# A change to a kernel

A Trainium2 kernel in raw Bass. Each change is traced through the code before it is run; then its result is given, and at the end why.

## The inputs

From the reference program:

~~~python
kernel_name = 'mk_recurrent_d1_jaxref_r4_e008f3'
_drawn_inputs = setup_inputs
def setup_inputs(seed: int=0):
    np.random.seed(seed)
    _w = jnp.asarray
    def _L0_attn_setup():
        import jax, jax.numpy as jnp
        import numpy as np
        D_MODEL = 256
        N_STATE = 256
        def _ssm_scan(A, B_x):
            a = jnp.broadcast_to(A, B_x.shape)
            def combine(c1, c2):
                a1, b1 = c1
                a2, b2 = c2
                return (a1 * a2, a2 * b1 + b2)
            _, h = jax.lax.associative_scan(combine, (a, B_x), axis=1)
            return h
        key = jax.random.key(seed)
        k_x, k_A, k_Bw, k_Bb, k_Cw, k_Cb = jax.random.split(key, 6)
        x = jax.random.normal(k_x, (8, 512, D_MODEL), dtype=jnp.float32)
        log_A = jax.random.normal(k_A, (N_STATE,), dtype=jnp.float32) * 0.1 - 1.0
        bnd_B = 1.0 / np.sqrt(D_MODEL)
        B_w = jax.random.uniform(k_Bw, (N_STATE, D_MODEL), minval=-bnd_B, maxval=bnd_B, dtype=jnp.float32)
        B_b = jax.random.uniform(k_Bb, (N_STATE,), minval=-bnd_B, maxval=bnd_B, dtype=jnp.float32)
        bnd_C = 1.0 / np.sqrt(N_STATE)
        C_w = jax.random.uniform(k_Cw, (D_MODEL, N_STATE), minval=-bnd_C, maxval=bnd_C, dtype=jnp.float32)
        C_b = jax.random.uniform(k_Cb, (D_MODEL,), minval=-bnd_C, maxval=bnd_C, dtype=jnp.float32)
        return {'x': x, 'log_A': log_A, 'B_w': B_w, 'B_b': B_b, 'C_w': C_w, 'C_b': C_b}
    _L0_attn_in = _L0_attn_setup()
    def _L0_ffn_setup():
        import jax, jax.numpy as jnp
        import numpy as np
        B, S, H, I, E, TOP_K = (1, 512, 256, 512, 8, 2)
        key = jax.random.key(seed)
        ks = jax.random.split(key, 6)
        x = jax.random.normal(ks[0], (B, S, H), dtype=jnp.float32)
        Wr = jax.random.normal(ks[1], (H, E), dtype=jnp.float32) * (1.0 / np.sqrt(H))
        br = jnp.zeros((E,), dtype=jnp.float32)
        W1 = jax.random.normal(ks[2], (E, H, I), dtype=jnp.float32) * (1.0 / np.sqrt(H))
        W3 = jax.random.normal(ks[3], (E, H, I), dtype=jnp.float32) * (1.0 / np.sqrt(H))
        W2 = jax.random.normal(ks[4], (E, I, H), dtype=jnp.float32) * (1.0 / np.sqrt(I))
        return {'x': x, 'Wr': Wr, 'br': br, 'W1': W1, 'W3': W3, 'W2': W2}
    _L0_ffn_in = _L0_ffn_setup()
    _d = {'L0_attn_x': _L0_attn_in['x'], 'L0_attn_log_A': _L0_attn_in['log_A'], 'L0_attn_B_w': _L0_attn_in['B_w'], 'L0_attn_B_b': _L0_attn_in['B_b'], 'L0_attn_C_w': _L0_attn_in['C_w'], 'L0_attn_C_b': _L0_attn_in['C_b'], 'L0_ffn_Wr': _L0_ffn_in['Wr'], 'L0_ffn_br': _L0_ffn_in['br'], 'L0_ffn_W1': _L0_ffn_in['W1'], 'L0_ffn_W3': _L0_ffn_in['W3'], 'L0_ffn_W2': _L0_ffn_in['W2']}
    _x0 = _d['L0_attn_x']
    _d['L0_attn_x'] = jax.random.normal(jax.random.fold_in(jax.random.key(seed), 1), (8, 1024, 256), dtype=_x0.dtype)
    del _x0
    return _d
def setup_inputs(seed=0):
    import zlib
    import numpy as np
    out = dict(_drawn_inputs(seed))
    spreads = {'L0_ffn_br': (0.0, 0.293)}
    factors = {'L0_attn_log_A': 64.0, 'L0_attn_B_b': 8.0, 'L0_attn_C_b': 6.491}
    for name, (base, spread) in spreads.items():
        noise = np.random.default_rng([zlib.crc32(name.encode()), seed]).standard_normal(out[name].shape)
        drawn = base * np.exp(spread * noise) if base else spread * noise
        out[name] = jnp.asarray(drawn.astype(out[name].dtype))
    for name, factor in factors.items():
        out[name] = (out[name] * factor).astype(out[name].dtype)
    return out
~~~

## The kernel

This version passes the check below. Parts that the changes do not touch are left out, as marked.

~~~python
from contextlib import ExitStack, contextmanager
import concourse.bass as bass
from concourse import mybir
P = 128
BATCH, SEQ, D = 8, 1024, 256
E, I = 8, 512
N_STATE = 256
EPS = 1e-5
T = BATCH * SEQ
TILES = T // P
CT = 4
CHUNKS = TILES // CT
CW = CT * P
KD = D // P
ROW = D + 2
KI = I // P
KN = N_STATE // P
TW = 2 * P
EXP_TILES = 2 * T // TW + E - 1
SLOT_TILES = EXP_TILES * TW // P
SLOTS = SLOT_TILES * P
PAIRS = 2 * TILES
W_COLS = 2 * KD * I + KI * D
W3_AT, W2_AT = KD * I, 2 * KD * I
W_PARTS = ((0, KD * I), (W3_AT, KD * I), (W2_AT, KI * D))
LO_AT = W2_AT
LN_GROUPS = ((0, 2), (2, 4), (4, 8), (8, 12), (12, 14), (14, 16))
LN_GROUP = [n for n, (a, b) in enumerate(LN_GROUPS) for c in range(a, b)]
XN_HOME = CHUNKS - 2
# ... lines 30 to 42 stand in the diff
        yield n * step + start
def build(nc, x, log_A, B_w, B_b, C_w, C_b, Wr, br, W1, W3, W2, out):
    f32, f32r, bf16, i32 = mybir.dt.float32, mybir.dt.float32r, mybir.dt.bfloat16, mybir.dt.int32
    ALU, ACT, AX = mybir.AluOpType, mybir.ActivationFunctionType, mybir.AxisListType
    x_v = x.rearrange("b (j p) d -> p (b j) d", p=P)
    out_v = out.rearrange("b (j p) d -> p (b j) d", p=P)
    xn_rows = nc.dram_tensor("xn_rows", [T + TW, ROW], f32).ap()
    xn_v = xn_rows[0:T, 0:D].rearrange("(j p) d -> p j d", p=P)
    weights_v = xn_rows[0:T, D:ROW].rearrange("(j p) k -> p j k", p=P)
    y_rows = nc.dram_tensor("y_rows", [T + TW, D], f32).ap()
    y_v = y_rows[0:T, :].rearrange("(j p) d -> p j d", p=P)
    ctx = ExitStack()
    with ctx:
        def sb(name, shape, dt, where=ctx):
            return where.enter_context(nc.sbuf_tensor(name, shape, dt))
        def sem(name):
            return ctx.enter_context(nc.semaphore(name))
        x_sb = sb("x_sb", [P, TILES, D], f32)
        h_sb = sb("h_sb", [P, BATCH * KN * SEQ], f32)
        ident = sb("ident", [P, P], f32)
        token_idx = sb("token_idx", [P, SLOT_TILES], i32)
        choice_of = sb("choice_of", [P, SLOT_TILES], f32)
        new_expert = sb("new_expert", [P, EXP_TILES], i32)
        weights = sb("weights", [P, TILES, 2], f32)
        A_sb = sb("A_sb", [P, KN], f32)
        Bb_sb = sb("Bb_sb", [P, KN], f32)
        with ExitStack() as head:
            xnT = sb("xnT", [P, CHUNKS, KD, CW], f32, head)
            scratch = sb("scratch", [P, 2 * CT * D], f32, head)
            BwT = sb("BwT", [P, KD, N_STATE], f32, head)
            Wr_sb = sb("Wr_sb", [P, KD, E], f32, head)
            Wr_q = sb("Wr_q", [P, KD, Q], f32, head)
            stats = sb("stats", [P, 4, CT, 6], f32, head)
            meanvar = sb("meanvar", [P, CHUNKS, CT, 2], f32, head)
            rstd = sb("rstd", [P, CHUNKS, CT], f32, head)
# ... lines 78 to 86 stand in the diff
            xg = sb("xg", [P, XG_RING, 2, ROW], f32, mid)
            xh = sb("xh", [P, KD * TW], f32r, mid)
            xl = sb("xl", [P, KD * TW], f32r, mid)
            hbuf = sb("hbuf", [P, KI * TW], f32, mid)
            hh = sb("hh", [P, 2, KI * TW], f32r, mid)
            hl = sb("hl", [P, 2, KI * TW], f32r, mid)
            y_sb = sb("y_sb", [P, Y_RING, 2, D], f32, mid)
            y_low = sb("y_low", [P, 2, D], f32, mid)
            w_slot = sb("w_slot", [P, SLOT_TILES], f32, mid)
        with ExitStack() as tail:
            Cw_raw = sb("Cw_raw", [P, KD, N_STATE], f32, tail)
            Cb_raw = sb("Cb_raw", [P, D], f32, tail)
            CwT = sb("CwT", [P, KN * D], f32, tail)
            Cb_rows = sb("Cb_rows", [P, 2 * D], f32r, tail)
            Cb_hi = sb("Cb_hi", [P, D], f32r, tail)
            pick = sb("pick", [P, P], f32r, tail)
            pad_to_weights = sb("pad_to_weights", [P, W_COLS - 2 * KN * D - 4 * D - P], f32, tail)
            yy = sb("yy", [P, CHUNKS, CT * D], f32, tail)
        del pad_to_weights
# ... lines 106 to 112 stand in the diff
            at = cursor[0]
            cursor[0] += cols
            assert cursor[0] <= BATCH * KN * SEQ
            v = h_sb[:, at:at + cols]
            return v if dt == f32 else v.bitcast(dt)
        Bw_raw = xnT[:, CHUNKS - 1, 0, :].rearrange("p (k d) -> p k d", k=KN)
# ... lines 119 to 141 stand in the diff
        bank = [ctx.enter_context(nc.psum_tensor(f"bank{n}", [P, 512], f32)) for n in range(8)]
        ps_logitsT, ps_logits = bank[6], (bank[4], bank[5], bank[7], bank[6])
        ps_rank, ps_count = bank[5], bank[6]
        ps_edges, ps_hist, ps_cum, ps_val = bank[7], bank[5], bank[6], bank[7]
        ps_gate, ps_up, ps_xT, ps_y = (bank[0], bank[1]), (bank[2], bank[3]), bank[4], (bank[5], bank[7])
        x_loaded = [sem(f"x_loaded{c}") for c in range(CHUNKS)]
        small_loaded = sem("small_loaded")
        bw_loaded = sem("bw_loaded")
        xn_stored = [sem(f"xn_stored{b}") for b in range(BATCH)]
        consts_ready = sem("consts_ready")
        pool_step = sem("pool_step")
        A_ready = sem("A_ready")
        BwT_psum, BwT_ready = sem("BwT_psum"), sem("BwT_ready")
        stats_ready, meanvar_ready, root_ready, rstd_ready = sem("stats_ready"), sem("meanvar_ready"), sem("root_ready"), sem("rstd_ready")
        xn_dve_ready, xn_pool_ready, xn_act_ready = sem("xn_dve_ready"), sem("xn_pool_ready"), sem("xn_act_ready")
        xnT_psum, xnT_ready, router_done = sem("xnT_psum"), sem("xnT_ready"), sem("router_done")
        Wr_ready, logitsT_ready, logits_psum = sem("Wr_ready"), sem("logitsT_ready"), sem("logits_psum")
# ... lines 159 to 168 stand in the diff
        raw_loaded = [sem(f"raw_loaded{n}") for n in (1, 3, 2)]
        w_high = [sem(f"w_high{n}") for n in (1, 3, 2)]
        w_low = [sem(f"w_low{n}") for n in (1, 3, 2)]
        xg_loaded = [sem(f"xg_loaded{q}") for q in range(XG_RING)]
        xT_psum, xh_ready, xl_ready = sem("xT_psum"), sem("xh_ready"), sem("xl_ready")
# ... lines 174 to 180 stand in the diff
        CwT_ready, Cb_hi_ready, Cb_ready = sem("CwT_ready"), sem("Cb_hi_ready"), sem("Cb_ready")
        y_loaded = [sem(f"y_loaded{c}") for c in range(CHUNKS)]
        s_psum = sem("s_psum")
        g_ready, u_ready, out_ready = sem("g_ready"), sem("u_ready"), sem("out_ready")
        out_stored = sem("out_stored")
        def h_half(g0, q):
            return h_sb[:, bass.ds(g0 * SEQ, KN * SEQ)].rearrange("p (m s) -> p m s", m=KN)[:, :, q * CW:(q + 1) * CW]
        def wait_apart(eng, semaphore, value):
            eng.wait_ge(semaphore, value)
            eng.sem_inc(waits_passed, 1)
        def w_part(n, low):
            at, cols = W_PARTS[n]
            if n == 2:
                return W_sb[:, 2 * at:2 * (at + cols)].rearrange("p (k s d) -> p k s d", k=KI, s=2)[:, :, low, :]
            return W_sb[:, low * LO_AT + at:low * LO_AT + at + cols]
        def raw_part(n):
            at, cols = W_PARTS[n]
            return raw[:, at:at + cols].rearrange("p (k d) -> p k d", k=KI) if n == 2 else raw[:, at:at + cols]
        block = ctx.enter_context(nc.Block())
        @block.sync
        def _(eng):
# ... lines 202 to 207 left out
            for c in range(CHUNKS):
                wait_xn(c)
                eng.dma_start(xn_v[:, c * CT:(c + 1) * CT, :], xn_of(c)).then_inc(xn_stored[c // 2], 16)
            W_v = (W1.rearrange("e (k p) i -> p e k i", p=P), W3.rearrange("e (k p) i -> p e k i", p=P),
                   W2.rearrange("e (k p) d -> p e k d", p=P))
            def zero_rows():
                eng.wait_ge(zeros_ready, 1)
                for n in range(ZERO_PARTS):
                    j = TILES // ZERO_PARTS
                    eng.dma_start(y_v[:, n * j:(n + 1) * j, :], zeros[:, 0:D].unsqueeze(1).broadcast_to([P, j, D])).then_inc(rows_zeroed, 16)
                for rows in (xn_rows, y_rows):
# ... lines 219 to 233 stand in the diff
            for row in CB_ROWS:
                eng.dma_start(Cb_raw[row:row + 1, :], C_b.rearrange("(a n) -> a n", a=1)).then_inc(c_loaded, 16)
            eng.wait_ge(tile_done, EXP_TILES)
            for q in range(Y_RING):
                eng.wait_ge(y_stored[q], 32 * len(range(q, EXP_TILES, Y_RING)))
# ... lines 239 to 243 left out
            for n in range(2):
                at = (CHUNKS - 1) * CT + n * CT // 2
                eng.wait_ge(out_ready, 2 * CHUNKS - 1 + n)
                eng.dma_start(out_v[:, at:at + CT // 2, :], x_sb[:, at:at + CT // 2, :]).then_inc(out_stored, 16)
            eng.wait_ge(out_stored, 16 * (CHUNKS + 1))
        @block.gpsimd
        def _(eng):
            done = [0]
            def link(ins):
                done[0] += 1
                ins.then_inc(pool_step, 1)
                eng.wait_ge(pool_step, done[0])
            for m in (ident, before):
                eng.memset(m[:, :], 0.0 if m is ident else 1.0).then_inc(pool_step, 1)
            eng.memset(ones, 1.0)
# ... lines 259 to 268 stand in the diff
            eng.affine_select(out=ident[:, :], in_=ident[:, :], compare_op=ALU.not_equal, fill=1.0, base=0,
                              pattern=[[-1, P]], channel_multiplier=1)
            eng.affine_select(out=before, in_=before, compare_op=ALU.is_gt, fill=0.0, base=0,
                              pattern=[[1, P]], channel_multiplier=-1).then_inc(consts_ready, 1)
            for c in range(CHUNKS):
                wait_apart(eng, rstd_ready, LN_GROUP[c] + 1)
                for t in POOL_TILES:
# ... lines 276 to 282 stand in the diff
            tile_no = iota_f[:, 0:EXP_TILES]
            link(eng.tensor_scalar(pool_t, tile_no, starts[:, 1:2], None, ALU.is_equal))
            for e in range(2, E):
                link(eng.tensor_scalar(pool_u, tile_no, starts[:, e:e + 1], float(e), ALU.is_equal, ALU.mult))
# ... lines 287 to 293 stand in the diff
                                           in_offset=bass.IndirectOffsetOnAxis(ap=token_idx[:, 2 * i + t:2 * i + t + 1], axis=0))\
                       .then_inc(xg_loaded[i % XG_RING], 16)
            def scatter(i):
                wait_apart(eng, y_ready, i + 1)
                if i:
                    eng.wait_ge(y_stored[(i - 1) % Y_RING], 32 * ((i - 1) // Y_RING + 1))
                for t in range(2):
                    eng.indirect_dma_start(out=y_rows,
                                           out_offset=bass.IndirectOffsetOnAxis(ap=token_idx[:, 2 * i + t:2 * i + t + 1], axis=0),
                                           in_=y_sb[:, i % Y_RING, t, :], in_offset=None, bounds_check=T + TW - 1, oob_is_err=True,
                                           compute_op=ALU.add)\
                       .then_inc(y_stored[i % Y_RING], 16)
            eng.wait_ge(tables_ready, 1)
# ... lines 307 to 313 stand in the diff
            for i in range(EXP_TILES):
                if i + XG_RING < EXP_TILES:
                    wait_apart(eng, slot_weighed, i + 1)
                    gather(i + XG_RING)
                scatter(i)
        @block.scalar
        def _(eng):
# ... lines 321 to 324 left out
            eng.dma_start(br_sb[:, :], br.rearrange("(a e) -> a e", a=1).broadcast_to([P, E])).then_inc(small_loaded, 16)
            def keep_xnT(c):
                eng.wait_ge(xnT_psum, c + 1)
                for k in range(KD):
                    last = eng.activation(xnT[:, c, k, :], bank[c % 2 * 2 + k][:, :], ACT.Copy)
                last.then_inc(xnT_ready, 1)
            def keep_logits(g):
# ... lines 332 to 334 left out
                eng.activation(logitsT[:, g % 2 * CW:(g % 2 + 1) * CW], ps_logitsT[:, :], ACT.Copy).then_inc(logitsT_ready, 1)
            def take_root(n):
                a, b = LN_GROUPS[n]
                eng.wait_ge(meanvar_ready, n + 1)
                eng.activation(root[:, a * CT:b * CT].rearrange("p (c t) -> p c t", t=CT), meanvar[:, a:b, :, 1], ACT.Sqrt,
                               bias=eps_sb[:, :]).then_inc(root_ready, 1)
            def scale_xn(c):
                eng.wait_ge(rstd_ready, LN_GROUP[c] + 1)
                for t in ACT_TILES:
                    last = eng.activation(xn_of(c)[:, t, :], x_sb[:, c * CT + t, :], ACT.Identity,
                                          scale=rstd[:, c, t:t + 1], bias=shift[:, c, t:t + 1])
# ... lines 346 to 349 left out
            eng.activation(BwT[:, :, :], bank[5][:, :].rearrange("p (k n) -> p k n", k=KD), ACT.Copy).then_inc(BwT_ready, 1)
            eng.wait_ge(small_loaded, 64)
            eng.activation(Wr_q[:, :, 0:E], Wr_sb[:, :, :], ACT.Copy).then_inc(Wr_ready, 1)
# ... lines 353 to 357 left out
                    take_root(LN_GROUP[c + 1])
                if c >= 7 and c % 4 == 3:
                    keep_logits(c // 4 - 1)
            keep_xnT(CHUNKS - 1)
# ... lines 362 to 368 stand in the diff
            for c in range(BX_BEFORE):
                if c == 2:
                    eng.wait_ge(top2_ready, 1)
                    eng.activation(weights[:, :, 1], m2, ACT.Exp).then_inc(ratio_ready, 1)
                if c == 3:
                    eng.activation(A_sb[:, :], A_sb[:, :], ACT.Sigmoid).then_inc(A_ready, 1)
                    eng.wait_ge(weights_ready, 1)
# ... lines 376 to 403 stand in the diff
                return eng.value_load(new_expert[0:1, bass.ds(i, 1)], min_val=0, max_val=E - 1)
            def high_if(e, n):
# ... lines 406 to 423 stand in the diff
            def silu(i, n):
                if not isinstance(i, int) or i:
                    eng.wait_ge(hl_ready, 2 * i + (n - 1))
                eng.wait_ge(gate_psum, 2 * i + (n + 1))
# ... lines 428 to 431 left out
            def keep_y_low(i):
                eng.wait_ge(slot_weighed, i + 1)
                for t in range(2):
                    eng.activation(y_low[:, t, :], ps_y[t][:, D:2 * D], ACT.Identity, scale=w_slot[:, bass.ds(2 * i + t, 1)]).then_inc(y_low_ready, 1)
# ... lines 436 to 475 left out
            eng.wait_ge(tile_done, EXP_TILES)
# ... lines 477 to 481 left out
        def _(eng):
            done = [0]
            def link(ins, between=lambda: None):
                done[0] += 1
                ins.then_inc(dve_step, 1)
                between()
                eng.wait_ge(dve_step, done[0])
# ... lines 489 to 498 left out
            def invert_root(n, a, b, between):
                mean, var = meanvar[:, a:b, :, 0], meanvar[:, a:b, :, 1]
                r0, t0, t1 = (v[:, at + a * CT:at + b * CT].rearrange("p (c t) -> p c t", t=CT)
# ... lines 502 to 508 left out
                eng.scalar_tensor_tensor(out=shift[:, a:b, :], in0=mean, scalar=-1.0, in1=r, op0=ALU.mult, op1=ALU.mult).then_inc(rstd_ready, 1)
# ... lines 510 to 528 left out
            def tiles(v):
# ... lines 530 to 535 left out
            eng.wait_ge(xn_stored[BATCH - 1], 32)
# ... lines 537 to 553 left out
            eng.tensor_tensor(m2, m2, m1, ALU.subtract).then_inc(top2_ready, 1)
# ... lines 555 to 559 left out
            eng.tensor_tensor(w2, w2, w1, ALU.subtract).then_inc(weights_ready, 1)
# ... lines 561 to 570 left out
            link(eng.tensor_tensor_scan(ends, ones[:, 0:E], tiles_of, 0.0, ALU.mult, ALU.add))
            link(eng.tensor_tensor(starts, ends, tiles_of, ALU.subtract))
            link(eng.tensor_scalar(base, starts, float(TW), None, ALU.mult))
            eng.tensor_tensor(T3, T3, per_expert(base), ALU.add)
            link(eng.tensor_tensor(T0, T0, per_expert(base), ALU.add))
            eng.tensor_tensor(T1, T1, T3, ALU.mult).then_inc(slots_ready, 1)
            link(eng.tensor_tensor(T2, T2, T3, ALU.mult))
            by_choice = slot.rearrange("p (j k) -> p j k", k=2)
            eng.tensor_reduce(by_choice[:, :, 0], T1, AX.X, ALU.add)
            link(eng.tensor_reduce(by_choice[:, :, 1], T2, AX.X, ALU.add))
            def halves(value, value_i, part, lo, hi):
                link(eng.tensor_copy(value_i, value))
                link(eng.tensor_single_scalar(part, value_i, P - 1, ALU.bitwise_and))
                link(eng.tensor_copy(lo, part))
                link(eng.tensor_single_scalar(part, value_i, 7, ALU.logical_shift_right))
                link(eng.tensor_copy(hi, part))
            halves(slot, slot_i, part_i, slot_lo, slot_hi)
# ... lines 588 to 629 stand in the diff
                return eng.value_load(new_expert[0:1, bass.ds(i, 1)], min_val=0, max_val=E - 1)
            def low_if(e, n):
                with eng.If(e > 0):
                    eng.wait_ge(w_high[n], e + 1)
                    low(n)
            def x_low(i, q):
                eng.wait_ge(xh_ready, i + 1)
                eng.tensor_tensor(xl[:, :], ps_xT[:, :], xh[:, :].bitcast(f32), ALU.subtract).then_inc(xl_ready, 1)
                for t in range(2):
                    at = bass.ds(2 * i + t, 1)
                    last = eng.scalar_tensor_tensor(out=w_slot[:, at], in0=xg[:, q, t, D + 1:D + 2], scalar=choice_of[:, at],
                                                    in1=xg[:, q, t, D:D + 1], op0=ALU.mult, op1=ALU.add)
                last.then_inc(slot_weighed, 1)
            def mul_up(i, n):
# ... lines 644 to 646 left out
                eng.tensor_tensor(half, half, ps_up[n][:, :], ALU.mult).then_inc(h_ready, 1)
            def h_low(i, r, n):
                cols = slice(n * 512, (n + 1) * 512)
                eng.wait_ge(hh_ready, 2 * i + (n + 1))
                eng.tensor_tensor(hl[:, r, cols], hbuf[:, cols], hh[:, r, cols].bitcast(f32), ALU.subtract).then_inc(hl_ready, 1)
# ... lines 652 to 659 left out
            def expert_step(i, n, stored=None, w2=True, gate=True, xT=True):
# ... lines 661 to 672 left out
                if xT:
                    x_low(i + 2, (n + 2) % XG_RING)
                h_low(i + 1, 1 - r, 0)
                if xT:
                    low_if(e_next, 1)
                h_low(i + 1, 1 - r, 1)
# ... lines 679 to 684 stand in the diff
            expert_step(-1, 3, w2=False)
            eng.wait_ge(A_ready, 1)
            eng.wait_ge(bx_ready, 2 * CHUNKS)
            def step_and_scan(i0, n, **how):
                expert_step(i0 + n, n, **how)
                h_b = h_sb[:, bass.ds(i0 * (KN * SEQ // 4), KN * SEQ)]
                at = n * CW
                if n % 2:
                    eng.wait_ge(scan_done, i0 + n)
                eng.tensor_tensor_scan(h_b[:, at:at + CW], A_sb[:, n // 2:n // 2 + 1].broadcast_to([P, CW]),
                                       h_b[:, at:at + CW], h_b[:, at - 1:at] if n % 2 else 0.0,
                                       ALU.mult, ALU.add).then_inc(scan_done, 1)
            for n in range(4):
                step_and_scan(0, n, w2=n > 0, stored=32 if n == 3 else None)
            with loop(eng, 4, 4 * BATCH, 4) as i0:
# ... lines 700 to 710 left out
            eng.wait_ge(dve_step, done[0])
# ... lines 712 to 718 left out
            for n in range(2):
                eng.tensor_tensor(Cb_rows[low, n * D:(n + 1) * D], Cb_raw[low, :], Cb_hi[low, :].bitcast(f32), ALU.subtract).then_inc(Cb_ready, 1)
            def apply(c):
                eng.wait_ge(g_ready, c + 1)
                for n, b in enumerate(S_BANKS[c % len(S_BANKS)]):
                    two = yy[:, c, n * 512:(n + 1) * 512]
                    eng.wait_ge(s_psum, 2 * c + n + 1)
                    eng.tensor_tensor(two, two, bank[b][:, :], ALU.mult).then_inc(u_ready, 1)
            def add_x(c, n):
                eng.wait_ge(u_ready, 2 * c + n + 1)
                x_g = x_sb[:, c * CT + n * CT // 2:c * CT + (n + 1) * CT // 2, :].rearrange("p t d -> p (t d)")
                eng.tensor_tensor(x_g, yy[:, c, n * 512:(n + 1) * 512], x_g, ALU.add).then_inc(out_ready, 1)
# ... lines 731 to 738 left out
        def _(eng):
# ... lines 740 to 764 left out
            def transpose_logits(g):
                eng.wait_ge(logitsT_ready, g + 1)
                for t in range(CT):
                    at = g % 2 * CW + t * P
# ... lines 769 to 782 left out
            def make_bx(c, q, reused, between=lambda n: None):
                for m in range(KN):
                    if reused:
                        eng.wait_ge(bx_ready, 2 * c + m - 3)
                    for k in range(KD):
                        last = eng.matmul(bank[2 * q + m][:, :], BwT[:, k, m * P:(m + 1) * P],
                                          xnT[:, bass.ds(c, 1), k, :].rearrange("p a c -> p (a c)"), start=k == 0, stop=k == KD - 1)
                        if k < KD - 1:
                            between(m * KD + k)
                    last.then_inc(bx_psum, 1)
                    between(m * KD + KD - 1)
            for c in range(3):
                make_bx(c, c % 2, c >= 2)
            eng.wait_ge(top2_ready, 1)
            eng.matmul(ps_rank[:, :], before, tab[3], start=True, stop=True)
            eng.matmul(ps_count[:, :], ones, tab[3], start=True, stop=True).then_inc(rank_psum, 1)
            for c in range(3, 5):
                make_bx(c, c % 2, True)
            eng.wait_ge(slots_ready, 1)
# ... lines 802 to 834 stand in the diff
                    for t in range(2):
                        last = eng.transpose(ps_xT[:, k * TW + t * P:k * TW + (t + 1) * P], xg[:, r, t, k * P:(k + 1) * P], ident[:, :])
                last.then_inc(xT_psum, 1)
            def product(o, w_at, done):
                for m in range(KI):
                    part = o[m // 2][:, m % 2 * TW:(m % 2 + 1) * TW]
                    for k in range(KD):
                        at = w_at + k * I + m * P
                        high, low = W_sb[:, at:at + P], W_sb[:, LO_AT + at:LO_AT + at + P]
# ... lines 844 to 846 left out
                        last = eng.matmul(part, high, x_l, start=False, stop=k == KD - 1)
                    if m % 2:
                        last.then_inc(done, 1)
            def gate(i, first=False):
                if not first:
# ... lines 852 to 859 left out
            def down(i, r, first=False, last=False):
                if last:
                    eng.wait_ge(hl_ready, 2 * i + 2)
                    eng.wait_ge(w_low[2], E)
# ... lines 864 to 867 left out
                for t in range(2):
                    for k in range(KI):
                        at = 2 * (W2_AT + k * D)
# ... lines 871 to 901 left out
            eng.wait_ge(scan_done, 4 * BATCH)
# ... lines 903 to 916 left out
            for c in range(CHUNKS):
                if c == 2:
                    eng.wait_ge(y_ready, EXP_TILES)
# ... lines 920 to 935 left out
~~~

## The check

Each version is built for the chip and then run in the instruction-level simulator with its race detector on. The run must end, and the outputs must be finite and agree with the reference within bounds. A version can fail by a data race, a semaphore race, a deadlock, NaN or inf, wrong values, a read of memory that it has not written, or a refusal by the build. The simulator fills memory that was never written with NaN and refuses most reads of bytes that still belong to an earlier tile. The race detector takes semaphore waits and drains, with what follows from them, as order. Queue order serves between TensorE's matmuls and transposes, except in the row-tile case below; on another engine it does not order a compute instruction's write after an earlier compute instruction's read, whatever the distance. It also counts as data races, when nothing orders them, two engines on one PSUM bank and 32-partition quadrant, reads included; two matmuls from different row tiles of one tiling mode into one bank and quadrant; and two Pool instructions in which different Q7 cores both read or both write the same 16 partitions, the cores being counted from each operand's start partition. A wait on an engine's compute instruction covers its earlier compute instructions. Most reads of SBUF or PSUM bytes last written under another tensor's name are refused, padding included.

## Change 1, to the kernel above

~~~diff
--- before.py
+++ after.py
@@ -30,13 +30,13 @@
 DVE_TILES, POOL_TILES, ACT_TILES = (0,), (1,), (2, 3)
 Q = 32
 LOWEST = -3.0e38
-XG_RING, Y_RING, OH_RING = 4, 2, 8
+XG_RING, Y_RING, OH_RING = 4, 2, 3
 CB_ROWS = (0, 32)
 S_BANKS = ((0, 1), (2, 3), (4, 6), (5, 7))
-BX_BEFORE = 8
 ZERO_PARTS = 4
-BX_PAIRS = PAIRS // (CHUNKS - BX_BEFORE)
-ACT_PAIRS = (5, 13)
+BX_BEFORE, BX_AFTER = 7, 12
+BATCH_TILES = 4
+BATCHES = TILES // BATCH_TILES
 @contextmanager
 def loop(eng, start, end, step):
     with eng.Fori(0, (end - start) // step) as n:
@@ -78,9 +78,7 @@
             shift = sb("shift", [P, CHUNKS, CT], f32, head)
             br_sb = sb("br_sb", [P, E], f32, head)
             eps_sb = sb("eps_sb", [P, 1], f32, head)
-            distance = sb("distance", [P, 2, SLOT_TILES], bf16, head)
-            minus_val = sb("minus_val", [P, 1], f32, head)
-            zero_bf = sb("zero_bf", [P, SLOT_TILES], bf16, head)
+            zero_bf = sb("zero_bf", [P, 2 * SLOT_TILES], bf16, head)
         with ExitStack() as mid:
             raw = sb("raw", [P, W_COLS], f32, mid)
             W_sb = sb("W_sb", [P, 2 * W_COLS], f32r, mid)
@@ -106,7 +104,7 @@
         def xn_of(c):
             part = h_sb[:, c * CT * D:(c + 1) * CT * D] if c < XN_HOME else scratch[:, (c - XN_HOME) * CT * D:(c - XN_HOME + 1) * CT * D]
             return part.rearrange("p (t d) -> p t d", t=CT)
-        zeros = xnT[:, 3, 0, 0:ROW]
+        zeros = xnT[:, 2, 0, 0:ROW]
         tab = [scratch[:, n * 512:(n + 1) * 512] for n in range(4)]
         cursor = [(BATCH - 1) * KN * SEQ]
         def late(cols, dt=f32):
@@ -119,23 +117,31 @@
         root, newton = xnT[:, CHUNKS - 1, 1, 0:TILES], xnT[:, CHUNKS - 1, 1, TILES:3 * TILES]
         before = late(P)
         ones = late(P)
-        iota_bf = late(SLOT_TILES // 2, bf16)
+        iota_two = late(SLOT_TILES, bf16)
         iota_f = late(SLOT_TILES)
-        token_val = late(2)
+        token_val = late(1)
         rank_desc = late(E)
         slot = tab[3][:, 2 * SLOT_TILES:2 * SLOT_TILES + PAIRS]
-        slot_lo, slot_hi = late(PAIRS), late(PAIRS)
+        slot_lo, slot_hi = late(PAIRS // 2, bf16), late(PAIRS // 2, bf16)
         m1, m2 = late(TILES), late(TILES)
         key = tab[3][:, 512 - TILES:512]
         total, tiles_of, ends, starts, base = late(E), late(E), late(E), late(E), late(E)
         total_i = late(E, i32)
-        edge, edge_lo, edge_hi = late(4), late(4), late(4)
+        edge, edge_lo, edge_hi = late(4), late(2, bf16), late(2, bf16)
         edge_i, edge_part = late(4, i32), late(4, i32)
-        logitsT = h_sb[:, cursor[0]:cursor[0] + 2 * CW]
-        L_ring = late(OH_RING * P // 2, bf16).rearrange("p (r c) -> p r c", r=OH_RING)
-        R_ring = late(OH_RING * SLOT_TILES // 2, bf16).rearrange("p (r c) -> p r c", r=OH_RING)
+        logitsT = late(2 * CW)
+        def one_hot_places(flat, tiles, cols):
+            return flat[:, 0:tiles * 2 * cols].rearrange("p (n c k) -> p n c k", n=tiles, k=2)
+        edge_L = one_hot_places(logitsT[:, 0:CW].bitcast(bf16), 2, P)
+        edge_R = one_hot_places(logitsT[:, CW:2 * CW].bitcast(bf16), 2, SLOT_TILES) if 2 * SLOT_TILES <= CW else None
+        rings = xnT[:, 3:BX_BEFORE, :, :].rearrange("p c k n -> p (c k n)").bitcast(bf16)
+        L_cols, R_cols = 2 * BATCH_TILES * P, 2 * BATCH_TILES * SLOT_TILES
+        L_ring = [one_hot_places(rings[:, r * L_cols:(r + 1) * L_cols], BATCH_TILES, P) for r in range(OH_RING)]
+        R_ring = [one_hot_places(rings[:, OH_RING * L_cols + r * R_cols:OH_RING * L_cols + (r + 1) * R_cols], BATCH_TILES, SLOT_TILES)
+                  for r in range(OH_RING)]
         wide = [tab[1 + n // 3][:, (n % 3) * SLOT_TILES:(n % 3 + 1) * SLOT_TILES] for n in range(8)]
-        hist, cum, val, t0, t1, t2 = wide[0], wide[1], wide[2], wide[3], wide[4], wide[5]
+        hist, cum, val, t0, token_step = wide[0], wide[1], wide[2], wide[3], wide[4]
+        trash = hist
         t0_i, t1_i = wide[6].bitcast(i32), wide[7].bitcast(i32)
         slot_i, part_i = t0_i[:, 0:PAIRS], t1_i[:, 0:PAIRS]
         pool_u, pool_t, pool_v = (tab[0][:, n * SLOT_TILES:n * SLOT_TILES + EXP_TILES] for n in range(3))
@@ -159,10 +165,9 @@
         dve_step, waits_passed = sem("dve_step"), sem("waits_passed")
         top2_ready, rank_psum, slots_ready = sem("top2_ready"), sem("rank_psum"), sem("slots_ready")
         ratio_ready, weights_ready, w_stored = sem("ratio_ready"), sem("weights_ready"), sem("w_stored")
-        zeros_ready, rows_zeroed, trash_ready = sem("zeros_ready"), sem("rows_zeroed"), sem("trash_ready")
+        zeros_ready, rows_zeroed, token_step_ready = sem("zeros_ready"), sem("rows_zeroed"), sem("token_step_ready")
         edges_psum, edges_ready = sem("edges_psum"), sem("edges_ready")
-        hist_psum, hist_ready, cum_psum, cum_used = sem("hist_psum"), sem("hist_ready"), sem("cum_psum"), sem("cum_used")
-        onehot_act_ready, near_ready = sem("onehot_act_ready"), sem("near_ready")
+        hist_psum, hist_ready, cum_psum, cum_ready = sem("hist_psum"), sem("hist_ready"), sem("cum_psum"), sem("cum_ready")
         onehot_ready, onehot_used, table_psum, tables_ready = sem("onehot_ready"), sem("onehot_used"), sem("table_psum"), sem("tables_ready")
         tiles_ready = sem("tiles_ready")
         bx_psum, bx_ready = sem("bx_psum"), sem("bx_ready")
@@ -174,7 +179,7 @@
         gate_psum, up_psum, silu_ready, h_ready = sem("gate_psum"), sem("up_psum"), sem("silu_ready"), sem("h_ready")
         hh_ready, hl_ready = sem("hh_ready"), sem("hl_ready")
         tile_done, y_low_ready, y_ready = sem("tile_done"), sem("y_low_ready"), sem("y_ready")
-        slot_weighed = sem("slot_weighed")
+        slot_weighed, choice_ready = sem("slot_weighed"), sem("choice_ready")
         y_stored = [sem(f"y_stored{q}") for q in range(Y_RING)]
         scan_done = sem("scan_done")
         c_loaded, rows_cleared, CwT_psum = sem("c_loaded"), sem("rows_cleared"), sem("CwT_psum")
@@ -219,15 +224,16 @@
                     cols = rows.shape[1]
                     eng.dma_start(rows[T:T + TW, :].rearrange("(t p) d -> p t d", p=P),
                                   zeros[:, 0:cols].unsqueeze(1).broadcast_to([P, 2, cols])).then_inc(rows_zeroed, 16)
-            eng.wait_ge(bx_psum, 2 * 3)
+            eng.wait_ge(bx_psum, 2 * 2)
             for e in range(E):
                 for n, (at, cols) in enumerate(W_PARTS):
                     if e:
                         eng.wait_ge(w_low[n], e)
+                    elif n == 2:
+                        zero_rows()
+                        eng.wait_ge(rows_zeroed, 16 * (ZERO_PARTS + 2))
                     k = W_v[n].shape[2]
                     eng.dma_start(raw[:, at:at + cols].rearrange("p (k i) -> p k i", k=k), W_v[n][:, e, :, :]).then_inc(raw_loaded[n], 16)
-                if e == 0:
-                    zero_rows()
             for n in range(3):
                 eng.wait_ge(w_low[n], E)
             eng.dma_start(Cw_raw[:, :, :], C_w.rearrange("(k p) n -> p k n", p=P)).then_inc(c_loaded, 16)
@@ -259,10 +265,9 @@
             eng.memset(eps_sb[:, :], EPS)
             eng.memset(zero_bf[:, :], 0.0)
             eng.memset(Wr_q[:, :, :], 0.0)
-            eng.iota(iota_bf, [[1, SLOT_TILES]], base=0, channel_multiplier=0, allow_small_or_imprecise_dtypes=True)
+            eng.iota(iota_two, [[1, SLOT_TILES], [0, 2]], base=0, channel_multiplier=0, allow_small_or_imprecise_dtypes=True)
             eng.iota(iota_f, [[1, SLOT_TILES]], base=0, channel_multiplier=0, allow_small_or_imprecise_dtypes=True)
-            eng.iota(token_val, [[P, 2]], base=1, channel_multiplier=1, allow_small_or_imprecise_dtypes=True)
-            eng.iota(minus_val[:, :], [[0, 1]], base=-1 - P, channel_multiplier=-1, allow_small_or_imprecise_dtypes=True)
+            eng.iota(token_val, [[0, 1]], base=1, channel_multiplier=1, allow_small_or_imprecise_dtypes=True)
             eng.iota(rank_desc, [[-1, E]], base=E, channel_multiplier=0, allow_small_or_imprecise_dtypes=True)
             done[0] += 2
             eng.wait_ge(pool_step, done[0])
@@ -276,7 +281,7 @@
                     last = eng.tensor_scalar(xn_of(c)[:, t, :], x_sb[:, c * CT + t, :], meanvar[:, c, t, 0:1], rstd[:, c, t:t + 1],
                                              ALU.subtract, ALU.mult)
                 last.then_inc(xn_pool_ready, 1)
-            eng.wait_ge(bx_psum, 2 * 4)
+            eng.wait_ge(bx_psum, 2 * 3)
             eng.memset(zeros, 0.0).then_inc(zeros_ready, 1)
             eng.wait_ge(slots_ready, 1)
             eng.wait_ge(edges_psum, 1)
@@ -287,7 +292,13 @@
                 link(eng.tensor_tensor(pool_t, pool_t, pool_u, ALU.add))
             eng.tensor_copy(new_expert[:, :], pool_t).then_inc(tiles_ready, 1)
             eng.wait_ge(cum_psum, 1)
-            eng.iota(hist, [[0, EXP_TILES], [P, 2]], base=T, channel_multiplier=1, allow_small_or_imprecise_dtypes=True).then_inc(trash_ready, 1)
+            link(eng.iota(trash, [[0, EXP_TILES], [P, 2]], base=T, channel_multiplier=1, allow_small_or_imprecise_dtypes=True))
+            wait_apart(eng, cum_ready, 1)
+            link(eng.tensor_copy(t0_i, cum))
+            link(eng.tensor_single_scalar(t0_i, t0_i, TILES - 1, ALU.bitwise_and))
+            link(eng.tensor_copy(token_step, t0_i))
+            link(eng.tensor_scalar(token_step, token_step, float(P), -1.0, ALU.mult, ALU.add))
+            eng.tensor_tensor(token_step, token_step, trash, ALU.subtract).then_inc(token_step_ready, 1)
             def gather(i):
                 for t in range(2):
                     eng.indirect_dma_start(out=xg[:, i % XG_RING, t, :], out_offset=None, in_=xn_rows,
@@ -307,7 +318,7 @@
             for b in range(BATCH):
                 eng.wait_ge(xn_stored[b], 32)
             eng.wait_ge(rows_zeroed, 16 * (ZERO_PARTS + 2))
-            eng.wait_ge(bx_psum, 2 * CHUNKS)
+            eng.wait_ge(bx_psum, 2 * BX_AFTER)
             eng.wait_ge(w_stored, 16)
             for i in range(XG_RING):
                 gather(i)
@@ -362,7 +373,7 @@
             keep_logits(CHUNKS // 4 - 1)
             def keep_bx(c0, q, m):
                 eng.wait_ge(bx_psum, 2 * (c0 + q) + m + 1)
-                if isinstance(c0, int) and q == m == 0 and c0 < XN_HOME:
+                if q == m == 0 and c0 < XN_HOME:
                     eng.wait_ge(xn_stored[c0 // 2], 32)
                 eng.activation(h_half(c0, q)[:, m, :], bank[2 * q + m][:, :], ACT.Identity,
                                bias=Bb_sb[:, m:m + 1]).then_inc(bx_ready, 1)
@@ -376,28 +387,9 @@
                     eng.dma_start(weights_v, weights[:, :, :], allow_slow_non_contiguous=True).then_inc(w_stored, 16)
                 for m in range(KN):
                     keep_bx(c // 2 * 2, c % 2, m)
-            def one_hots(s, k):
-                r, n = ACT_PAIRS[k] % OH_RING, s * BX_PAIRS + ACT_PAIRS[k]
-                eng.wait_ge(onehot_used, n + 1)
-                for v, value in ((0, slot_lo), (1, slot_hi)):
-                    last = eng.activation(distance[:, v, :], iota_bf, ACT.Abs, bias=value[:, bass.ds(n, 1)], scale=-1.0)
-                last.then_inc(near_ready, 1)
-                eng.wait_ge(near_ready, s * len(ACT_PAIRS) + k + 1)
-                eng.activation(L_ring[:, r, :], distance[:, 0, 0:P], ACT.Relu, bias=token_val[:, 1:2], scale=minus_val[:, :])
-                eng.activation(R_ring[:, r, :], distance[:, 1, :], ACT.Relu, bias=ones[:, 0:1], scale=-1.0).then_inc(onehot_act_ready, 1)
-            def one_hots_and_bx(c0, q, keep=True):
+            for c in range(BX_BEFORE, BX_AFTER):
                 for m in range(KN):
-                    for k, at in enumerate(ACT_PAIRS):
-                        if at * KN // BX_PAIRS == m:
-                            one_hots(c0 + (q - BX_BEFORE), k)
-                    if keep:
-                        keep_bx(c0, q, m)
-            for b in range(BX_BEFORE // 2, BATCH):
-                eng.wait_ge(xn_stored[b], 32)
-            eng.wait_ge(hist_ready, 1)
-            with loop(eng, BX_BEFORE, CHUNKS - 2, 2) as c0:
-                for q in range(2):
-                    one_hots_and_bx(c0, q)
+                    keep_bx(c // 2 * 2, c % 2, m)
             def high(n):
                 eng.activation(w_part(n, 0), raw_part(n), ACT.Copy).then_inc(w_high[n], 1)
             def next_expert(i):
@@ -406,18 +398,16 @@
                 with eng.If(e > 0):
                     eng.wait_ge(raw_loaded[n], e * 16 + 16)
                     high(n)
-            for q in range(2):
-                one_hots_and_bx(CHUNKS - 2, q, keep=False)
-            eng.wait_ge(bx_psum, 2 * 9)
-            eng.wait_ge(rows_zeroed, 16 * (ZERO_PARTS + 2))
+            eng.wait_ge(table_psum, 1)
             for n in range(3):
                 eng.wait_ge(raw_loaded[n], 16)
                 high(n)
-            eng.wait_ge(tables_ready, 1)
-            eng.wait_ge(tiles_ready, 1)
-            for q in range(2):
+            for c in range(BX_AFTER, CHUNKS):
+                if c == CHUNKS - 2:
+                    eng.wait_ge(tables_ready, 1)
+                    eng.wait_ge(tiles_ready, 1)
                 for m in range(KN):
-                    keep_bx(CHUNKS - 2, q, m)
+                    keep_bx(c // 2 * 2, c % 2, m)
             def x_high(i):
                 eng.wait_ge(xT_psum, i + 1)
                 eng.activation(xh[:, :], ps_xT[:, :], ACT.Copy).then_inc(xh_ready, 1)
@@ -588,42 +578,39 @@
             eng.wait_ge(edges_psum, 1)
             link(eng.tensor_copy(edge, ps_edges[:, :].rearrange("p (g c) -> p g c", g=4)[:, :, 0]))
             halves(edge, edge_i, edge_part, edge_lo, edge_hi)
-            def one_hots(r, lo, hi, v, sem_ready):
-                if v is None:
-                    eng.tensor_scalar(L_ring[:, r, :], iota_bf[:, 0:P], lo, None, ALU.is_equal)
-                else:
-                    eng.tensor_scalar(L_ring[:, r, :], iota_bf[:, 0:P], lo, v, ALU.is_equal, ALU.mult)
-                eng.tensor_scalar(R_ring[:, r, :], iota_bf, hi, None, ALU.is_equal).then_inc(sem_ready, 1)
-            for g in range(4):
-                one_hots(g, edge_lo[:, g:g + 1], edge_hi[:, g:g + 1], None, edges_ready)
+            def one_hots(out, index, tiles, cols):
+                iota = iota_two[:, 0:2 * cols].rearrange("p (c k) -> p c k", k=2).unsqueeze(1).broadcast_to([P, tiles, cols, 2])
+                two = index.rearrange("p (n k) -> p n k", k=2).unsqueeze(2).broadcast_to([P, tiles, cols, 2])
+                return eng.tensor_tensor(out, iota, two, ALU.is_equal)
+            def batch(b):
+                r, at = b % OH_RING, slice(b * 2 * BATCH_TILES, (b + 1) * 2 * BATCH_TILES)
+                if b >= OH_RING:
+                    eng.wait_ge(onehot_used, b - OH_RING + 1)
+                def compare_hi():
+                    one_hots(R_ring[r], slot_hi[:, at], BATCH_TILES, SLOT_TILES)
+                link(one_hots(L_ring[r], slot_lo[:, at], BATCH_TILES, P), compare_hi)
+                flat = L_ring[r].rearrange("p n c k -> p (n c k)")
+                eng.tensor_scalar(flat, flat, token_val, None, ALU.mult).then_inc(onehot_ready, 1)
+            one_hots(edge_L, edge_lo, 2, P)
+            one_hots(edge_R, edge_hi, 2, SLOT_TILES).then_inc(edges_ready, 1)
             eng.wait_ge(hist_psum, 1)
             eng.tensor_copy(hist, ps_hist[:, 0:SLOT_TILES]).then_inc(hist_ready, 1)
+            batch(0)
             eng.wait_ge(cum_psum, 1)
             link(eng.tensor_tensor_scan(t0, ones[:, 0:1].broadcast_to([P, SLOT_TILES]), ps_cum[:, SLOT_TILES:2 * SLOT_TILES], 0.0, ALU.mult, ALU.add))
             link(eng.tensor_tensor(t0, t0, ps_cum[:, SLOT_TILES:2 * SLOT_TILES], ALU.subtract))
-            link(eng.tensor_tensor(cum, t0, ps_cum[:, 0:SLOT_TILES], ALU.add))
-            with eng.Fori(0, PAIRS // BX_PAIRS) as s:
-                for at in range(BX_PAIRS):
-                    if at not in ACT_PAIRS:
-                        n, r = s * BX_PAIRS + at, at % OH_RING
-                        eng.wait_ge(onehot_used, n + 1)
-                        one_hots(r, slot_lo[:, bass.ds(n, 1)], slot_hi[:, bass.ds(n, 1)], token_val[:, r % 2:r % 2 + 1], onehot_ready)
+            eng.tensor_tensor(cum, t0, ps_cum[:, 0:SLOT_TILES], ALU.add).then_inc(cum_ready, 1)
+            for b in range(1, BATCHES):
+                batch(b)
+            eng.wait_ge(token_step_ready, 1)
             eng.wait_ge(table_psum, 1)
-            link(eng.tensor_copy(val, ps_val[:, 0:SLOT_TILES]))
-            link(eng.tensor_scalar(t0_i, val, -1.0, 0.0, ALU.add, ALU.max))
-            eng.wait_ge(trash_ready, 1)
-            eng.scalar_tensor_tensor(out=hist, in0=val, scalar=1.0, in1=hist, op0=ALU.is_lt, op1=ALU.mult)
-            eng.tensor_scalar(val, val, 1.0, None, ALU.is_ge)
-            link(eng.tensor_single_scalar(t1_i, t0_i, P - 1, ALU.bitwise_and))
-            link(eng.tensor_copy(t0, t1_i))
-            link(eng.tensor_single_scalar(t1_i, t0_i, 7, ALU.logical_shift_right))
-            eng.tensor_copy(choice_of[:, :], t1_i)
-            link(eng.tensor_copy(t0_i, cum))
-            link(eng.tensor_single_scalar(t1_i, t0_i, TILES - 1, ALU.bitwise_and))
-            link(eng.tensor_copy(t2, t1_i))
-            link(eng.scalar_tensor_tensor(out=t0, in0=t2, scalar=float(P), in1=t0, op0=ALU.mult, op1=ALU.add))
-            link(eng.tensor_tensor(val, t0, val, ALU.mult))
-            eng.tensor_tensor(token_idx[:, :], val, hist, ALU.add).then_inc(tables_ready, 1)
+            first, second = ps_val[:, 0:SLOT_TILES], ps_val[:, SLOT_TILES:2 * SLOT_TILES]
+            link(eng.tensor_copy(val, first))
+            link(eng.tensor_tensor(val, val, second, ALU.add))
+            link(eng.scalar_tensor_tensor(out=t0, in0=val, scalar=1.0, in1=token_step, op0=ALU.is_ge, op1=ALU.mult))
+            link(eng.tensor_tensor(val, val, trash, ALU.add))
+            eng.tensor_tensor(token_idx[:, :], t0, val, ALU.add).then_inc(tables_ready, 1)
+            eng.tensor_scalar(choice_of[:, :], second, 1.0, None, ALU.is_ge).then_inc(choice_ready, 1)
             def low(n):
                 eng.tensor_tensor(w_part(n, 1), raw_part(n), w_part(n, 0).bitcast(f32), ALU.subtract).then_inc(w_low[n], 1)
             def next_expert(i):
@@ -679,6 +666,7 @@
             for n in range(2):
                 eng.wait_ge(w_high[n], 1)
                 low(n)
+            eng.wait_ge(choice_ready, 1)
             x_low(0, 0)
             eng.wait_ge(w_high[2], 1)
             low(2)
@@ -802,33 +790,33 @@
             for g in range(4):
                 last = eng.transpose(ps_edges[:, g * P:(g + 1) * P], tab[0][:, g * P:(g + 1) * P], ident[:, :])
             last.then_inc(edges_psum, 1)
-            for c in range(5, 7):
+            for c in range(5, BX_BEFORE):
                 make_bx(c, c % 2, True)
-            eng.wait_ge(edges_ready, 4)
+            eng.wait_ge(edges_ready, 1)
             for g in range(4):
-                last = eng.matmul(ps_hist[:, 0:SLOT_TILES], L_ring[:, g, :], R_ring[:, g, :], start=g == 0, stop=g == 3)
+                last = eng.matmul(ps_hist[:, 0:SLOT_TILES], edge_L[:, g // 2, :, g % 2], edge_R[:, g // 2, :, g % 2], start=g == 0, stop=g == 3)
             last.then_inc(hist_psum, 1)
+            eng.matmul(ps_val[:, 0:2 * SLOT_TILES], zero_bf[:, 0:P], zero_bf[:, :], start=True, stop=False)
             eng.wait_ge(hist_ready, 1)
             eng.matmul(ps_cum[:, 0:SLOT_TILES], before, hist, start=True, stop=False)
             eng.matmul(ps_cum[:, 0:SLOT_TILES], ident[:, :], hist, start=False, stop=True)
             eng.matmul(ps_cum[:, SLOT_TILES:2 * SLOT_TILES], ones, hist, start=True, stop=True).then_inc(cum_psum, 1)
-            eng.matmul(ps_val[:, 0:SLOT_TILES], zero_bf[:, 0:P], zero_bf[:, :], start=True, stop=False).then_inc(onehot_used, OH_RING)
-            make_bx(7, 1, True)
-            def invert(s, at):
-                by_act = sum(a < at for a in ACT_PAIRS)
-                if at in ACT_PAIRS:
-                    eng.wait_ge(onehot_act_ready, s * len(ACT_PAIRS) + by_act + 1)
-                else:
-                    eng.wait_ge(onehot_ready, s * (BX_PAIRS - len(ACT_PAIRS)) + at - by_act + 1)
-                eng.matmul(ps_val[:, 0:SLOT_TILES], L_ring[:, at % OH_RING, :], R_ring[:, at % OH_RING, :],
-                           start=False, stop=False).then_inc(onehot_used, 1)
-            with eng.Fori(0, (CHUNKS - BX_BEFORE) // 2) as s:
-                for q in range(2):
-                    def some_pairs(n):
-                        for k in range(BX_PAIRS // 4):
-                            invert(s * 2 + q, n * (BX_PAIRS // 4) + k)
-                    make_bx(s * 2 + (BX_BEFORE + q), q, True, between=some_pairs)
-            eng.matmul(ps_val[:, 0:SLOT_TILES], zero_bf[:, 0:P], zero_bf[:, :], start=False, stop=True).then_inc(table_psum, 1)
+            def invert(b):
+                eng.wait_ge(onehot_ready, b + 1)
+                for n in range(BATCH_TILES):
+                    for k in range(2):
+                        last = eng.matmul(ps_val[:, k * SLOT_TILES:(k + 1) * SLOT_TILES], L_ring[b % OH_RING][:, n, :, k],
+                                          R_ring[b % OH_RING][:, n, :, k], start=False, stop=False)
+                last.then_inc(onehot_used, 1)
+            for c in range(BX_BEFORE, BX_AFTER):
+                def some_batches(n):
+                    at, of = (c - BX_BEFORE) * KN * KD + n, (BX_AFTER - BX_BEFORE) * KN * KD
+                    for b in range(at * BATCHES // of, (at + 1) * BATCHES // of):
+                        invert(b)
+                make_bx(c, c % 2, True, between=some_batches)
+            eng.matmul(ps_val[:, 0:2 * SLOT_TILES], zero_bf[:, 0:P], zero_bf[:, :], start=False, stop=True).then_inc(table_psum, 1)
+            for c in range(BX_AFTER, CHUNKS):
+                make_bx(c, c % 2, True)
             def transpose_x(r, loaded):
                 eng.wait_ge(xg_loaded[r], loaded)
                 for k in range(KD):
~~~

### Trace

1. The hunks in order.
 - Constants: `OH_RING` 8→3, `BX_BEFORE` 7, `BX_AFTER` 12, `BATCH_TILES` 4, so `BATCHES` 16.
 - Head: `distance` and `minus_val` go, `zero_bf` doubles.
 - `zeros` moves from `xnT` chunk 3 to chunk 2.
 - Late tables: `iota_two`, bf16 `slot_lo/hi` and `edge_lo/hi`; `logitsT` is now allocated and shared by `edge_L/R`; rings move to `xnT` chunks 3–6; `trash` aliases `hist`.
 - Semaphores: `token_step_ready`, `cum_ready`, `choice_ready` added; near/act/cum_used/trash removed.
 - sync: raw loads start at `bx_psum` 4, with `zero_rows` before W2.
 - Pool: iotas, `zeros` wait of 6, new `token_step` chain, gather wait of 24.
 - ACT: one-hots go, static `keep_bx`, `table_psum` wait before `high`.
 - DVE: batched one-hots, new decode of `ps_val`.
 - PE: edge operands, `invert(b)`, two-column table.

2. Space. The head loses 568+4 bytes and gains 284, so it shrinks by 288 bytes. Estimated total: 131072 (`x_sb`, `h_sb`) + 512 + 1948 + about 78108 for the head = 211640 of about 212,800 bytes. Mid and tail are unchanged, so the peak does not rise. The late region starts at 14336 with 2048 columns. Its sum is 128+128+142+142+1+8+64+64+64+64+40+8+4+2+2+4+4+1024 = 1893, under the assert.

3. Ring sizes. `xnT[:, 3:7]` is 4096 fp32, or 8192 bf16. L takes 3·1024 and R takes 3·1136, together 6480. `edge_L` needs 512 and `edge_R` 568 of 1024 bf16 each. All fit.

4. Does `batch(0)` overwrite `xnT` before PE reads it? It follows `wait_ge(hist_psum, 1)`; PE issues that after `make_bx(6)`, and a wait covers earlier instructions. Chunks 3–6 are finished. `edge_L` overwrites `logitsT` after `edges_psum`, which follows the logits transposes on PE. Closed.

5. Ring reuse. `batch(3)` waits `onehot_used >= 1`, the increment of `invert(0)`; `batch(15)` waits 13, that of `invert(12)`, the last user of slot 0. In `batch`, `link` increments on L, issues R, then waits before the in-place multiply; `onehot_ready` sits on the multiply and covers R. Both directions close.

6. `some_batches`: `at` runs 0..19 and `of` is 20. The first range is 0..0 and empty, at=10 gives 8..8 and empty, at=19 gives 15..16. All 16 batches come once. Bank 7 is separate from the open groups in banks 0–3.

7. PSUM bits. One `start=True` zero matmul covers 284 columns of bank 7, and everything after has `start=False`; per the Trainium skill's PSUM page, set bits mean accumulation, so the two column blocks coexist. `ps_edges` shares bank 7, but DVE's read precedes `edges_ready`, which PE waits for first. DVE's last read of `second` is covered by `choice_ready`, before `x_low(0, 0)`; PE next reaches bank 7 in `down`, after later DVE products.

8. Mid overlays, in columns from the head base. `raw` is 0..3072, so W1, W3 and W2 lie on chunks 0, 1, 2. `bx_psum` 4 frees chunks 0 and 1. W2 waits for `rows_zeroed`, and `zeros` in chunk 2 is written after `bx_psum` 6. `W_sb` is 3072..9216, chunks 3–8; ACT writes it after `table_psum`, hence after chunk 11 and every ring read. `xg` is 9216..11280, chunks 9 to 11, behind `bx_psum` 24. `xl` reaches 12304 in chunk 12, but DVE writes it after `xh_ready`, which follows all `keep_bx`. Closed.

9. `h_sb`. `keep_bx(14, ...)` destroys the late tables; ACT first waits `tables_ready` and `tiles_ready`. After those, Pool and DVE read none of the late tables. Chunks 8, 10 and 12 each wait their own `xn_stored`, replacing the removed group wait.

10. Can the waits form a cycle? PE at `make_bx(11)` needs `bx_ready` 20, chunk 9, which ACT gives without `table_psum`. ACT then waits for `table_psum`; PE needs only DVE batches, which need `onehot_used`. `make_bx(12)` needs at most `bx_ready` 22, given before that wait. `raw_loaded` needs `zeros_ready`, which needs only `bx_psum` 6. `tables_ready` needs `token_step_ready`, which needs `cum_ready`, raised before batch 1. No cycle.

11. Scratch sharing. Pool's `iota(trash)` overwrites `hist` after `cum_psum`, so PE's reads are over. `t0_i` is `tab[3][0:142]`, used by DVE as `slot_i` well before `cum_ready`. DVE rewrites `t0` after `token_step_ready`, which follows its earlier reads through `cum_ready`. Each Pool step is linked.

12. Values. A filled slot has `val` = p+1; `token_step` = 128·tile − 1 − trash; the sum is 128·tile + p. An empty slot gives trash. The choice is `second >= 1`, the old bit 7. Integers up to 142 are exact in bf16. `index` for tile n and choice k is slot column 2n+k, matching `by_choice`.

13. Operand legality. The compare has three free dimensions, the three 3-D patterns of the Trainium skill's DVE page. Each new DVE instruction has at most one PSUM input, and Pool touches none. What remains is `eng.tensor_single_scalar(t0_i, t0_i, TILES - 1, ALU.bitwise_and)` on Pool, an int32 operation formerly on VectorE. The Trainium skill does not say whether Pool takes it. No printed line refuses it, but none shows an earlier use.

14. Weighing: orders, counts, overlays and values close. The riskiest memory access is the ring over `xnT` chunks 3–6, closed by `wait_ge(hist_psum, 1)` and ACT's `wait_ge(table_psum, 1)`. The residual doubt is a build refusal of Pool's bitwise operation. A pass is forecast.

Verdict before the run: it passes the check (chance of passing: 66 in 100).

### Result

The version was refused by the build.

~~~text
AssertionError: tensor_scalar on nc.gpsimd: op0=bitwise_and and op1=bypass must each be one of bypass, add, subtract, mult, max, min, is_equal, is_gt, is_ge, is_le, is_lt, the Pool engine's TENSOR_SCALAR op set (neuron-cc: NCC_IXCG966 "Instruction engine check failed (Pool)"; a bit-vector op pair is a Vector-engine-only form there, NCC_IBIR766). not_equal and the bit-vector ops run on nc.vector.tensor_scalar; divide, pow, mod and abs_max on neither engine's tensor_scalar
  line 922, in kernel: build(nc, *args, out)
  line 255, in build: @block.gpsimd
  line 298, in _: link(eng.tensor_single_scalar(t0_i, t0_i, TILES - 1, ALU.bitwise_and))
~~~

## Trying a fix

Step 13 found it: the message's `op0=bitwise_and` at line 298 is Pool's `tensor_single_scalar` on `t0_i`, absent from Pool's op set. The repair takes the remainder on VectorE, which produces `cum`; `cum_ready` then rises with the finished `t0_i`. No other printed Pool line uses a bit-vector op.

~~~diff
--- before.py
+++ after.py
@@ -295,6 +295,4 @@
             link(eng.iota(trash, [[0, EXP_TILES], [P, 2]], base=T, channel_multiplier=1, allow_small_or_imprecise_dtypes=True))
             wait_apart(eng, cum_ready, 1)
-            link(eng.tensor_copy(t0_i, cum))
-            link(eng.tensor_single_scalar(t0_i, t0_i, TILES - 1, ALU.bitwise_and))
             link(eng.tensor_copy(token_step, t0_i))
             link(eng.tensor_scalar(token_step, token_step, float(P), -1.0, ALU.mult, ALU.add))
@@ -600,5 +598,7 @@
             link(eng.tensor_tensor_scan(t0, ones[:, 0:1].broadcast_to([P, SLOT_TILES]), ps_cum[:, SLOT_TILES:2 * SLOT_TILES], 0.0, ALU.mult, ALU.add))
             link(eng.tensor_tensor(t0, t0, ps_cum[:, SLOT_TILES:2 * SLOT_TILES], ALU.subtract))
-            eng.tensor_tensor(cum, t0, ps_cum[:, 0:SLOT_TILES], ALU.add).then_inc(cum_ready, 1)
+            link(eng.tensor_tensor(cum, t0, ps_cum[:, 0:SLOT_TILES], ALU.add))
+            link(eng.tensor_copy(t0_i, cum))
+            eng.tensor_single_scalar(t0_i, t0_i, TILES - 1, ALU.bitwise_and).then_inc(cum_ready, 1)
             for b in range(1, BATCHES):
                 batch(b)
~~~

VectorE already masks int32 in `halves`, and its two new producers are linked. Pool's `wait_apart(eng, cum_ready, 1)` now orders its copy after the mask. `t0_i` shares columns only with `slot_i`, whose reads are finished, and nothing rewrites it before `token_step_ready`. No space or semaphore is added. The remaining risk is a second fault hidden by the refusal: Pool's int32 to fp32 copy, the four-dimensional compares or a race in the overlays. A pass is more likely than not. Chance of passing: 77 in 100.

The patched version passed the check.

The run confirms that Pool takes the remaining copy and arithmetic and that the refusal hid no second fault that the check finds; the patched version was not run on a chip. The patch cures the fault: the refused instruction is gone from Pool's queue, and VectorE computes the same mask. It gives up part of the move to Pool: conversion and mask stand on DVE before batch 1. "`t0_i` shares columns only with `slot_i`" is false: the `ps_rank` matmul reads all of `tab[3]`, and `xn_of(15)` lies there too, both earlier.

## Why change 1 failed

The deciding rule comes from the build's message: an op that VectorE's `tensor_scalar` takes may be outside Pool's set, and the bit-vector ops are. Before the change the masking of `cum` stood on the DVE queue, where the message allows it: `link(eng.tensor_single_scalar(t1_i, t0_i, TILES - 1, ALU.bitwise_and))`.

On a chip. The build refuses this version, so no program exists and nothing reaches a chip.

The trace in hindsight. Step 13 singled out the exact line, said it was "formerly on VectorE", and then let it go with "No printed line refuses it, but none shows an earlier use." It left open whether an ALU op valid on VectorE is valid on Pool, and step 14 forecast a pass all the same.

The diff gave the warning. All the printed bitwise instructions of the passing kernel, in `halves` and in the table decode, stand on the DVE queue, and the printed Pool arithmetic uses only add, subtract, mult and comparisons. The full op set appears only in the message.

Step 14 ranked this doubt below a pass, although a refusal of an unconditional instruction is certain on every schedule. The column sum 1893, the overlay bounds, the ring waits and the batch split recount as the trace has them, and the patched version passed with all of them unchanged.

To carry over. When a change moves arithmetic from the Vector engine's queue to Pool's, check the ALU ops of each moved `tensor_scalar` or `tensor_single_scalar` against Pool's TENSOR_SCALAR set: bit-vector ops such as `bitwise_and` are refused there by the build.
